# A change to a kernel

A Trainium2 kernel in raw Bass. Each change is traced through the code before it is run; then its result is given, and at the end why.

## The inputs

From the reference program:

~~~python
kernel_name = 'mk_seq_preln_d1_jaxref_r4_629980'
_drawn_inputs = setup_inputs
def setup_inputs(seed: int=0):
    np.random.seed(seed)
    _w = jnp.asarray
    def _L0_attn_setup():
        import jax, jax.numpy as jnp
        import numpy as np
        HID = 512
        HEADS = 16
        HD = HID // HEADS
        EPS = 1e-06
        def _heads(x, b, s):
            return x.reshape(b, s, HEADS, HD).transpose(0, 2, 1, 3)
        key = jax.random.key(seed)
        ks = jax.random.split(key, 9)
        s = 1.0 / np.sqrt(HID)
        return {'hidden_states': jax.random.normal(ks[0], (4, 1024, HID), jnp.float32), 'q_w': jax.random.normal(ks[1], (HID, HID), jnp.float32) * s, 'q_b': jnp.zeros((HID,), jnp.float32), 'k_w': jax.random.normal(ks[2], (HID, HID), jnp.float32) * s, 'k_b': jnp.zeros((HID,), jnp.float32), 'v_w': jax.random.normal(ks[3], (HID, HID), jnp.float32) * s, 'v_b': jnp.zeros((HID,), jnp.float32), 'o_w': jax.random.normal(ks[4], (HID, HID), jnp.float32) * s, 'o_b': jnp.zeros((HID,), jnp.float32)}
    _L0_attn_in = _L0_attn_setup()
    def _L0_ffn_setup():
        import math
        import jax, jax.numpy as jnp
        import numpy as np
        NUM_EXPERTS = 8
        TOP_K = 2
        CAP_FACTOR = 1.25
        D_MODEL = 512
        D_HIDDEN = 2048
        B, S = (4, 512)
        key = jax.random.key(seed)
        ks = jax.random.split(key, 6)
        x = jax.random.normal(ks[0], (B, S, D_MODEL), dtype=jnp.float32)
        gating_w = jax.random.normal(ks[1], (D_MODEL, NUM_EXPERTS), dtype=jnp.float32) * (1.0 / math.sqrt(D_MODEL))
        w1 = jax.random.normal(ks[2], (NUM_EXPERTS, D_MODEL, D_HIDDEN), dtype=jnp.float32) * (1.0 / math.sqrt(D_MODEL))
        b1 = jnp.zeros((NUM_EXPERTS, D_HIDDEN), dtype=jnp.float32)
        w2 = jax.random.normal(ks[3], (NUM_EXPERTS, D_HIDDEN, D_MODEL), dtype=jnp.float32) * (1.0 / math.sqrt(D_HIDDEN))
        b2 = jnp.zeros((NUM_EXPERTS, D_MODEL), dtype=jnp.float32)
        return {'x': x, 'gating_w': gating_w, 'w1': w1, 'b1': b1, 'w2': w2, 'b2': b2}
    _L0_ffn_in = _L0_ffn_setup()
    _d = {'L0_attn_hidden_states': _L0_attn_in['hidden_states'], 'L0_attn_q_w': _L0_attn_in['q_w'], 'L0_attn_q_b': _L0_attn_in['q_b'], 'L0_attn_k_w': _L0_attn_in['k_w'], 'L0_attn_k_b': _L0_attn_in['k_b'], 'L0_attn_v_w': _L0_attn_in['v_w'], 'L0_attn_v_b': _L0_attn_in['v_b'], 'L0_attn_o_w': _L0_attn_in['o_w'], 'L0_attn_o_b': _L0_attn_in['o_b'], 'L0_ffn_gating_w': _L0_ffn_in['gating_w'], 'L0_ffn_w1': _L0_ffn_in['w1'], 'L0_ffn_b1': _L0_ffn_in['b1'], 'L0_ffn_w2': _L0_ffn_in['w2'], 'L0_ffn_b2': _L0_ffn_in['b2']}
    _x0 = _d['L0_attn_hidden_states']
    _d['L0_attn_hidden_states'] = jax.random.normal(jax.random.fold_in(jax.random.key(seed), 1), (4, 1024, 512), dtype=_x0.dtype)
    del _x0
    return _d
def setup_inputs(seed=0):
    import zlib
    import numpy as np
    out = dict(_drawn_inputs(seed))
    spreads = {'L0_attn_q_b': (0.0, 0.685),
     'L0_attn_k_b': (0.0, 0.8),
     'L0_attn_v_b': (0.0, 0.1),
     'L0_attn_o_b': (0.0, 0.1),
     'L0_ffn_b1': (0.0, 0.1),
     'L0_ffn_b2': (0.0, 0.1)}
    factors = {'L0_attn_q_w': 3.376}
    for name, (base, spread) in spreads.items():
        noise = np.random.default_rng([zlib.crc32(name.encode()), seed]).standard_normal(out[name].shape)
        drawn = base * np.exp(spread * noise) if base else spread * noise
        out[name] = jnp.asarray(drawn.astype(out[name].dtype))
    for name, factor in factors.items():
        out[name] = (out[name] * factor).astype(out[name].dtype)
    return out
~~~

## The kernel

This version passes the check below. Parts that the changes do not touch are left out, as marked.

~~~python
from contextlib import ExitStack
import concourse.bass as bass
from concourse import mybir
F32 = mybir.dt.float32
F32R = mybir.dt.float32r
I32 = mybir.dt.int32
ALU = mybir.AluOpType
ACT = mybir.ActivationFunctionType
AX = mybir.AxisListType
P = 128
HEAD_DIM = 32
LN_EPS = 1e-5
Z_EPS = 1e-6
W_EPS = 1e-8
CAPACITY_NUM, CAPACITY_DEN = 5, 4
TOP_K = 2
PAD = 1024
PAD_SLOTS = 512
def moe_block(nc, x_in, wq_t, bq, wk_t, bk, wv_t, bv, wo_t, bo, gate_w, w1, b1, w2, b2, out):
    B, S, D = x_in.shape
    E, _, HID = w1.shape
    T = B * S
    NT = S // P
    KC = D // P
    G = KC
    HPG = P // HEAD_DIM
    CAP = T * TOP_K * CAPACITY_NUM // (E * CAPACITY_DEN)
    STRIDE = CAP + P
    SLOTS = E * STRIDE
    BT = 4
    TT = BT * P
    MC = HID // P
    PAIRS = MC // 2
    HB = S // 512
    R = NT * E
    ROUTE_STEPS = 36 + NT
    TPE = 3
    XRING = 4
    RRING = 3
    QSLOTS = 3
# ... lines 41 to 43 left out
    normed = nc.dram_tensor("normed", [T + PAD, D], F32).ap()
    normed_t = normed[0:T, :].rearrange("(b t p) d -> b t p d", b=B, p=P)
    table = nc.dram_tensor("slot_table", [SLOTS + PAD_SLOTS, 2], F32).ap()
    ctx = ExitStack()
    with ctx:
        def sb(name, shape, dt=F32, scope=ctx):
            return scope.enter_context(nc.sbuf_tensor(name, shape, dt))
        def sem(name):
            return ctx.enter_context(nc.semaphore(name))
        bank = [ctx.enter_context(nc.psum_tensor(f"bank{i}", [P, 512], F32)) for i in range(8)]
# ... lines 54 to 57 left out
        FOURS, EXTRA, BEFORE, PACKED, COUNT = range(5)
# ... lines 59 to 137 left out
        n_ = sem
# ... lines 139 to 174 left out
        NTILES = B * NT
        W = P + HPG
        Z0 = 3 * R
        QC = HB * KC
        N_ATT = B * QC
        MATRICES = "vkqo"
        MATRIX_STEPS = (2, 2, 5, 8)
        STATS, NORM, TURN_X, VK, KV, QUERY = 0, 1, 2, 3, 4, 6
        RESIDUAL, NUM, TURN_A, OUT, TURN_N, LOGIT = 13, 13, 14, 15, 16, 16
        KVD = NT + KV
        ROUTE = NT + LOGIT
        STEPS = NTILES + LOGIT
        LAST_KEYS = NTILES + VK - OUT
        COUNTS, SCATTER = 3, 5
        EARLY_BATCHES = 2
        EARLY_TABLE = (EARLY_BATCHES - 1) * NT + ROUTE + SCATTER + 4
        EARLY_TURN = {EARLY_TABLE + 3: (0, 1), EARLY_TABLE + 4: (2, 3)}
        EARLY_W1 = {EARLY_TABLE - 1: 0, EARLY_TABLE + 5: 1}
        EARLY_W1_AT = {2 * j - 4: j for j in range(2, PAIRS)}
        EARLY_W2_AT = {2 * j - 1: j for j in range(1, PAIRS)}
        def tile_at(t, lag):
            v = t - lag
            return v if 0 <= v < NTILES else None
        def batch_at(t, lag):
            b, rest = divmod(t - lag, NT)
            return b if rest == 0 and 0 <= b < B else None
        def logit_bank(b):
            return bank[5] if b < B - 1 else bank[3]
        def out_bank(v):
            return bank[7] if v < LAST_KEYS else bank[2] if v < NTILES - NT else bank[4]
        def q_slot(half):
            return (half + 1) % QSLOTS
        carrier = n_("carrier")
        planned, plan_ready = n_("planned"), n_("plan_ready")
        def carry(eng):
            eng.sem_inc(carrier, 1)
        def tiles_of(eng, e):
            n = eng.value_load(plan[0:1, slice(e, e + 1) if isinstance(e, int) else bass.ds(e, 1)],
                               min_val=0, max_val=64 * (TPE * E + 1) + 63)
            return (n >> 4) & 3, (n >> 2) & 3, n & 3, n >> 6
        def matrix_half(m, half):
            return stage[:, m % 2, 1024 * half:1024 * (half + 1)].rearrange("p (c d) -> p c d", c=KC // 2)
        def alloc_b():
            names = {}
            def b(name, shape, dt=F32):
                names[name] = sb(name, shape, dt, pb)
            def raw(name, shape):
                with ExitStack() as over:
                    names[name] = sb(name, shape, F32, over)
# ... lines 224 to 227 left out
            b("et_lo", [P, KC, TT], F32R)
            b("xg", [P, BT, D])
            b("h32", [P, 2, TT])
            b("h_hi", [P, 4, TT], F32R)
            b("h_lo", [P, 4, TT], F32R)
            raw("w2_raw", [P, MC, D])
            b("w2_lo", [P, MC, D], F32R)
            b("w2_hi", [P, MC, D], F32R)
            b("ys", [P, BT, D])
            return names
        pa.close()
        nb = alloc_b()
        w1_hi, w1_lo, w2_hi, w2_lo = (nb[k] for k in ("w1_hi", "w1_lo", "w2_hi", "w2_lo"))
        w1_raw, w2_raw = nb["w1_raw"], nb["w2_raw"]
        xg, et_hi, et_lo, h32, h_hi, h_lo = (nb[k] for k in ("xg", "et_hi", "et_lo", "h32", "h_hi", "h_lo"))
        ys = nb["ys"]
        w1_landed = [n_(f"w1_landed{j}") for j in range(PAIRS)]
        w2_landed = [n_(f"w2_landed{j}") for j in range(PAIRS)]
        w1_split_hi, w1_ready = n_("w1_split_hi"), n_("w1_ready")
        w2_split_hi, w2_ready = n_("w2_split_hi"), n_("w2_ready")
        b1_landed, b1_copied = n_("b1_landed"), n_("b1_copied")
        b2_landed = n_("b2_landed")
        tabg_landed, tabs_copied = n_("tabg_landed"), n_("tabs_copied")
        gathered = [n_(f"gathered{i}") for i in range(BT)]
        added = [n_(f"added{i}") for i in range(BT)]
        adds_done = n_("adds_done")
        et_full, et_split_hi, et_ready = n_("et_full"), n_("et_split_hi"), n_("et_ready")
        h_full, h32_done, h_split_hi, h_ready = n_("h_full"), n_("h32_done"), n_("h_split_hi"), n_("h_ready")
        mm2_done = n_("mm2_done")
        y_read, y_done = n_("y_read"), n_("y_done")
        ctx.enter_context(pb)
        h_bank = bank[1:3]
        et_bank = bank[3:5]
        y_bank = [bank[i] for i in (0, 5, 6, 7)]
        LAG = 2
        TURN = 11
        EARLY_NEXT = 13
        W1_AT = {2 * j + 4: j for j in range(6)}
        W2_AT = {2 * j + 7: j for j in range(5)}
        block = ctx.enter_context(nc.Block())
        @block.sync
        def _(sp):
            def load_x(v):
                if v >= XRING:
                    sp.wait_ge(xn_done, v - XRING + 1)
                sp.dma_start(xb[:, v % XRING, :], xrows[v // NT, v % NT]).then_inc(x_landed[v % XRING], 16)
            def load_residual(v):
                if v >= RRING:
                    sp.wait_ge(x1_done, v - RRING + 1)
                sp.dma_start(xr[:, v % RRING, :], xrows[v // NT, v % NT]).then_inc(r_landed[v % RRING], 16)
            def load_matrix(m, w):
                if m >= 2:
                    sp.wait_ge(st_lo, 2 * (m - 1))
                for half in range(2):
                    sp.dma_start(matrix_half(m, half), w[256 * half:256 * (half + 1), :].rearrange("(c p) d -> p c d", p=P)) \
                        .then_inc(st_landed[2 * (m % 2) + half], 16)
            def store_rows(v):
                sp.wait_ge(x1_done, v + 1)
                sp.dma_start(out_t[v // NT, v % NT], x1[:, v % 2, :]).then_inc(x1_stored[v % 2], 16)
                sp.wait_ge(x1n_done, v + 1)
                sp.dma_start(normed_t[v // NT, v % NT], x1n[:, v % 2, :]).then_inc(x1n_stored[v % 2], 16)
            def store_pads():
                sp.wait_ge(dconst_done, 3)
                zeros = zrow[:].unsqueeze(1).to_broadcast([P, PAD // P, D])
                sp.dma_start(normed[T:T + PAD, :].rearrange("(r p) d -> p r d", p=P), zeros).then_inc(zrow_stored, 16)
                sp.dma_start(out[T:T + PAD, :].rearrange("(r p) d -> p r d", p=P), zeros).then_inc(zrow_stored, 16)
                sp.dma_start(table[0:SLOTS, :].rearrange("(p s) c -> p s c", p=P), tabinit[:]).then_inc(tab_stored, 16)
                sp.dma_start(table[SLOTS:SLOTS + PAD_SLOTS, :].rearrange("(p s) c -> p s c", p=P), padinit[:]) \
                    .then_inc(tab_stored, 16)
# ... lines 297 to 309 left out
            def load_w1(e, j):
                w1v = w1[e] if isinstance(e, int) else w1[bass.ds(e, 1)].rearrange("a d h -> (a d) h")
                sp.dma_start(w1_raw[:, :, 256 * j:256 * (j + 1)],
                             w1v[:, 256 * j:256 * (j + 1)].rearrange("(c p) h -> p c h", p=P)) \
                    .then_inc(w1_landed[j], 16)
            def load_w2(e, j):
                w2v = w2[e] if isinstance(e, int) else w2[bass.ds(e, 1)].rearrange("a h d -> (a h) d")
                sp.dma_start(w2_raw[:, 2 * j:2 * j + 2, :],
                             w2v[256 * j:256 * (j + 1), :].rearrange("(c p) d -> p c d", p=P)) \
                    .then_inc(w2_landed[j], 16)
            def load_b2(e):
                b2v = b2[e:e + 1, :] if isinstance(e, int) else b2[bass.ds(e, 1), :]
                sp.dma_start(b2_cur[:], b2v.rearrange("a d -> (a d)").partition_broadcast(P)).then_inc(b2_landed, 16)
            for t in range(1, STEPS):
# ... lines 324 to 333 left out
                if t == NTILES + KV:
                    sp.wait_ge(k_full, NTILES)
                    for j in range(PAIRS):
                        load_w1(0, j)
                    load_b2(0)
# ... lines 339 to 347 left out
            sp.wait_ge(o_full, NTILES)
            for j in range(5, PAIRS):
                load_w2(0, j)
            sp.wait_ge(plan_ready, 1)
            with sp.Fori(0, E - 1) as e:
                _, _, extra, before = tiles_of(sp, e)
                g = before + extra
                for s in range(1, MC + LAG, 2):
                    if s < MC:
                        sp.wait_ge(h_full, MC * g + s + 1)
                        carry(sp)
                        load_w1(e + 1, s // 2)
                    if s > LAG:
                        sp.wait_ge(mm2_done, MC * g + s - LAG + 1 + 4)
                        carry(sp)
                        load_w2(e + 1, s // 2 - 1)
                sp.wait_ge(y_read, BT * (g + 1) + 1)
                carry(sp)
                load_b2(e + 1)
        @block.gpsimd
        def _(pool):
# ... lines 369 to 391 left out
            def norm_scale(v, done, var, tmp_, out_, step_done, ready):
                pool.wait_ge(done, v + 1)
                nc.gpsimd.tensor_scalar(tmp_, var, LN_EPS, None, ALU.add).then_inc(step_done, 1)
                pool.wait_ge(step_done, v + 1)
                nc.gpsimd.tensor_tensor(out_, tmp_, nhalf[:], ALU.pow).then_inc(ready, 1)
            def load_table(e, t):
                at_ = (slice(e, e + 1) if isinstance(e, int) else bass.ds(e, 1),
                       slice(t, t + 1) if isinstance(t, int) else bass.ds(t, 1))
                first = pool.value_load(rows[0:1, at_[0], at_[1], 0], min_val=0, max_val=SLOTS + PAD_SLOTS - 3 * P)
                last = pool.value_load(rows[0:1, at_[0], at_[1], 1], min_val=0, max_val=SLOTS + PAD_SLOTS - P)
                carry(pool)
                nc.gpsimd.dma_start(tab_g[:, 0:3, :], table[bass.ds(first, 3 * P), :].rearrange("(h p) c -> p h c", p=P)) \
                    .then_inc(tabg_landed, 16)
                nc.gpsimd.dma_start(tab_g[:, 3, :], table[bass.ds(last, P), :]).then_inc(tabg_landed, 16)
            def gather(g):
                pool.wait_ge(tabg_landed, 32 * (g + 1))
                pool.wait_ge(et_full, KC * g + 1)
                carry(pool)
                for h in range(BT):
                    nc.gpsimd.indirect_dma_start(
                        out=xg[:, h, :], out_offset=None, in_=normed,
                        in_offset=bass.IndirectOffsetOnAxis(ap=tab_g[:, h, 0:1].bitcast(I32), axis=0),
                    ).then_inc(gathered[h], 16)
            def keep_table(g):
                for h in range(BT):
                    pool.wait_ge(gathered[h], 16 * (g + 1))
                carry(pool)
                nc.gpsimd.tensor_copy(tab_s[:], tab_g[:]).then_inc(tabs_copied, 1)
                pool.wait_ge(tabs_copied, g + 1)
            def add_rows(g):
                pool.wait_ge(y_done, BT * (g + 1))
                carry(pool)
                for h in range(BT):
                    nc.gpsimd.indirect_dma_start(
                        out=out, out_offset=bass.IndirectOffsetOnAxis(ap=tab_s[:, h, 0:1].bitcast(I32), axis=0),
                        in_=ys[:, h, :], in_offset=None, compute_op=ALU.add,
                    ).then_inc(added[h], 16)
                for h in range(BT):
                    pool.wait_ge(added[h], 16 * (g + 1))
                pool.sem_inc(adds_done, 1)
            pool.sem_inc(adds_done, 1)
            def scatter(b, c, first):
                pool.wait_ge(rec_done, TOP_K * b + c + 1)
                for i in range(first, first + NT // 2):
                    nc.gpsimd.indirect_dma_start(
                        out=table, out_offset=bass.IndirectOffsetOnAxis(ap=slot_i[:, c, i:i + 1], axis=0),
                        in_=rec[:, c, i, :], in_offset=None, bounds_check=SLOTS - 1, oob_is_err=False,
                    ).then_inc(scattered[(NT * c + i) % 4], 16)
            def scatter_landed(b):
                for q in range(4):
                    pool.wait_ge(scattered[q], 16 * (TOP_K * NT // 4) * (b + 1))
                pool.sem_inc(recs_free, 1)
            for t in range(STEPS):
                v = tile_at(t, RESIDUAL)
                if v is not None:
                    if v == 0:
                        pool.wait_ge(small_landed, 80)
                    pool.wait_ge(r_landed[v % RRING], 16 * (v // RRING + 1))
                    nc.gpsimd.tensor_tensor(xr[:, v % RRING, :], xr[:, v % RRING, :], bob[:], ALU.add) \
                        .then_inc(bo_added, 1)
                v = tile_at(t, OUT)
# ... lines 453 to 469 left out
                if t == EARLY_TABLE + 1:
# ... lines 471 to 475 left out
                    pool.wait_ge(tabg_landed, 32)
                    for h in range(BT):
                        nc.gpsimd.indirect_dma_start(
                            out=xg[:, h, :], out_offset=None, in_=normed[0:EARLY_BATCHES * S, :],
# ... lines 480 to 486 left out
            for c in range(TOP_K):
                for first in (0, NT // 2):
                    scatter(B - 1, c, first)
            scatter_landed(B - 1)
            for i in range(2):
# ... lines 492 to 499 left out
            def expert(e):
                _, _, extra, before = tiles_of(pool, e)
                with pool.Fori(0, TPE - 1) as t:
                    with pool.If(t < extra):
                        load_table(e, t + 1)
                        gather(before + t + 1)
                        add_rows(before + t)
                        keep_table(before + t + 1)
                load_table(e + 1, 0)
                gather(before + extra + 1)
                add_rows(before + extra)
                keep_table(before + extra + 1)
# ... lines 512 to 514 left out
        def _(act):
            def matrix_hi(m):
                for half in range(2):
                    act.wait_ge(st_landed[2 * (m % 2) + half], 16 * (m // 2 + 1))
                    nc.scalar.activation(whi[MATRICES[m]][:, 2 * half:2 * half + 2, :], matrix_half(m, half), ACT.Copy) \
                        .then_inc(st_hi, 1)
            act.sem_inc(h32_done, 2)
            def split_hi(src, dst, done):
                nc.scalar.activation(dst, src[:].rearrange("p (c t) -> p c t", c=KC), ACT.Copy).then_inc(done, 1)
            def w1_split(e, j):
                act.wait_ge(w1_landed[j], 16 * e + 16)
                nc.scalar.activation(w1_hi[:, :, 256 * j:256 * (j + 1)], w1_raw[:, :, 256 * j:256 * (j + 1)], ACT.Copy) \
                    .then_inc(w1_split_hi, 1)
            def w2_split(e, j):
                act.wait_ge(w2_landed[j], 16 * e + 16)
                nc.scalar.activation(w2_hi[:, 2 * j:2 * j + 2, :], w2_raw[:, 2 * j:2 * j + 2, :], ACT.Copy) \
                    .then_inc(w2_split_hi, 1)
            def rows_hi(g, k):
                act.wait_ge(et_full, KC * g + k + 2)
                src = h_bank[k % 2] if isinstance(g, int) and g == 0 else et_bank[k % 2]
                nc.scalar.activation(et_hi[:, k, :], src[:], ACT.Copy).then_inc(et_split_hi, 1)
            def y_weight(g, h):
                act.wait_ge(tabs_copied, g + 1)
                act.wait_ge(y_read, BT * g + h + 2)
                nc.scalar.activation(ys[:, h, :], ys[:, h, :], ACT.Copy, scale=tab_s[:, h, 1:2]).then_inc(y_done, 1)
            def b1_load(e, before):
                src = b1_all[:, e, :] if isinstance(e, int) else b1_all[:, bass.ds(e, 1), :].rearrange("p a c -> p (a c)")
                act.wait_ge(h32_done, MC * before + 2)
                carry(act)
                nc.scalar.activation(b1_cur[:], src, ACT.Copy).then_inc(b1_copied, 1)
                act.wait_ge(b1_copied, e + 1)
                carry(act)
            def relu(g, mm):
                act.wait_ge(h_full, MC * g + mm + 1)
                act.wait_ge(h_ready, MC * g + mm + 1)
                nc.scalar.activation(h32[:, mm % 2, :], h_bank[mm % 2][:], ACT.Relu, bias=b1_cur[:, mm:mm + 1]) \
                    .then_inc(h32_done, 1)
            def tile(e, g, final, last):
                split = final and not last
                for mm in range(4, MC):
                    relu(g, mm)
                    if split and mm in W1_AT:
                        w1_split(e + 1, W1_AT[mm])
                    if split and mm in W2_AT:
                        w2_split(e + 1, W2_AT[mm])
                tile_end(e, g, split, last)
            def tile_end(e, g, split, last):
                act.wait_ge(h_full, MC * (g + 1))
                rows_hi(g + 1, 0)
                rows_hi(g + 1, 1)
                rows_hi(g + 1, 2)
                rows_hi(g + 1, 3)
                if split:
                    b1_load(e + 1, g + 1)
                    w1_split(e + 1, 6)
                    w2_split(e + 1, 5)
                for h in range(BT):
                    y_weight(g, h)
                if last:
                    return
                relu(g + 1, 0)
                if split:
# ... lines 577 to 584 left out
            for t in range(STEPS):
# ... lines 586 to 626 left out
                if r is not None:
                    act.wait_ge(q_full, r + 1)
                    if r == 0:
                        act.wait_ge(bq_ready, 2)
                    else:
                        act.wait_ge(qp_done, r)
                    nc.scalar.activation(qe[:], bank[1][:], ACT.Relu, scale=-1.0, bias=bq_neg[:, r % KC:r % KC + 1]) \
# ... lines 634 to 641 left out
            def early_weights(mm):
                if mm in EARLY_W1_AT:
                    w1_split(0, EARLY_W1_AT[mm])
                if mm in EARLY_W2_AT:
                    w2_split(0, EARLY_W2_AT[mm])
# ... lines 647 to 659 left out
            early_weights(1)
            for mm in range(2, MC):
                relu(0, mm)
                early_weights(mm)
            act.wait_ge(plan_ready, 1)
            tile_end(0, 0, False, False)
            def expert(e, last):
                _, _, extra, before = tiles_of(act, e)
                with act.Fori(0, TPE - 1) as t:
                    with act.If(t < extra):
                        tile(e, before + t, False, False)
                tile(e, before + extra, True, last)
            with act.Fori(0, E - 1) as e:
                expert(e, False)
            expert(E - 1, True)
        @block.vector
        def _(dve):
            ve_ = nc.vector
            dve.sem_inc(h_ready, 2)
            dve.sem_inc(y_read, 1)
            dve.sem_inc(et_ready, 1)
            ve_.memset(ones[:], 1.0)
            ve_.memset(zrow[:], 0.0).then_inc(dconst_done, 1)
# ... lines 683 to 700 left out
            def matrix_lo(m):
                for half in range(2):
                    two = slice(2 * half, 2 * half + 2)
                    dve.wait_ge(st_hi, 2 * m + half + 1)
                    ve_.tensor_tensor(wlo[MATRICES[m]][:, two, :], matrix_half(m, half),
                                      whi[MATRICES[m]][:, two, :].bitcast(F32), ALU.subtract).then_inc(st_lo, 1)
            def split_lo(src, dst, hi, done):
                ve_.tensor_tensor(dst, src[:].rearrange("p (c t) -> p c t", c=KC), hi.bitcast(F32),
                                  ALU.subtract).then_inc(done, 1)
            def w1_lo_part(e, j):
                dve.wait_ge(w1_split_hi, PAIRS * e + j + 1)
                cols = slice(256 * j, 256 * (j + 1))
                ve_.tensor_tensor(w1_lo[:, :, cols], w1_raw[:, :, cols], w1_hi[:, :, cols].bitcast(F32),
                                  ALU.subtract).then_inc(w1_ready, 1)
            def w2_lo_part(e, j):
                dve.wait_ge(w2_split_hi, PAIRS * e + j + 1)
                two = slice(2 * j, 2 * j + 2)
                ve_.tensor_tensor(w2_lo[:, two, :], w2_raw[:, two, :], w2_hi[:, two, :].bitcast(F32),
                                  ALU.subtract).then_inc(w2_ready, 1)
            def rows_lo(g, k):
                dve.wait_ge(et_split_hi, KC * g + k + 1)
                src = h_bank[k % 2] if isinstance(g, int) and g == 0 else et_bank[k % 2]
                ve_.tensor_tensor(et_lo[:, k, :], src[:], et_hi[:, k, :].bitcast(F32), ALU.subtract) \
                    .then_inc(et_ready, 1)
            def y_bias(e, g):
                dve.wait_ge(b2_landed, 16 * (e + 1))
                dve.wait_ge(adds_done, g + 1)
                for h in range(BT):
                    dve.wait_ge(mm2_done, MC * (g + 1) + 4)
                    ve_.tensor_tensor(ys[:, h, :], y_bank[h][:], b2_cur[:], ALU.add).then_inc(y_read, 1)
            def hidden(g, mm):
                v = MC * g + mm
                dve.wait_ge(h32_done, v + 3)
                dve.wait_ge(mm2_done, v + 1)
                ve_.tensor_copy(h_hi[:, mm % 4, :], h32[:, mm % 2, :]).then_inc(h_split_hi, 1)
                dve.wait_ge(h_split_hi, v + 1)
                ve_.tensor_tensor(h_lo[:, mm % 4, :], h32[:, mm % 2, :], h_hi[:, mm % 4, :].bitcast(F32),
                                  ALU.subtract).then_inc(h_ready, 1)
            def tile(e, g, final, last):
                split = final and not last
                for mm in range(4, MC):
                    hidden(g, mm)
                    if split and mm in W1_AT:
                        w1_lo_part(e + 1, W1_AT[mm])
                    if split and mm in W2_AT:
                        w2_lo_part(e + 1, W2_AT[mm])
                tile_end(e, g, split, last)
            def tile_end(e, g, split, last):
                rows_lo(g + 1, 0)
                rows_lo(g + 1, 1)
                rows_lo(g + 1, 2)
                rows_lo(g + 1, 3)
                if split:
                    w1_lo_part(e + 1, 6)
                    w2_lo_part(e + 1, 5)
                y_bias(e, g)
                if last:
                    return
                hidden(g + 1, 0)
                if split:
# ... lines 761 to 768 left out
            def normalize_x(v):
                dve.wait_ge(rstd_done, v + 1)
                if v >= 2:
                    dve.wait_ge(xt_full, v - 1)
                ve_.tensor_scalar(xn[:, v % 2, :], xb[:, v % XRING, :], mv[:, v % 2, 0:1], rstd[:, v % 2:v % 2 + 1],
                                  ALU.subtract, ALU.mult).then_inc(xn_done, 1)
            def statistics(v):
                dve.wait_ge(x_landed[v % XRING], 16 * (v // XRING + 1))
                if v >= 2:
                    dve.wait_ge(xn_done, v - 1)
                ve_.bn_stats(stats[:, v % 2, :], xb[:, v % XRING, :]).then_inc(stats_done, 1)
                dve.wait_ge(stats_done, v + 1)
                ve_.bn_aggr(mv[:, v % 2, :], stats[:, v % 2, :]).then_inc(mv_done, 1)
# ... lines 782 to 813 left out
            def normalize_x1(v):
                dve.wait_ge(rstd2_done, v + 1)
                if v >= 2:
                    dve.wait_ge(x1n_stored[v % 2], 16 * (v // 2))
                    dve.wait_ge(nt_full, v - 1)
                ve_.tensor_scalar(x1n[:, v % 2, :], x1[:, v % 2, :], mv2[:, 0:1], rstd2[:], ALU.subtract,
                                  ALU.mult).then_inc(x1n_done, 1)
            def keys(v):
                dve.wait_ge(k_full, v + 1)
                if v >= 1:
                    dve.wait_ge(kp_done, v)
                ve_.tensor_tensor(kt[:], bank[1][:], bkb[:], ALU.add).then_inc(kt_done, 1)
            def keys_mapped(v):
                dve.wait_ge(ke_done, v + 1)
                if v >= 2:
                    dve.wait_ge(kv_acc, v - 1)
                ve_.scalar_tensor_tensor(out=kp[:, v % 2, :], in0=kt[:], scalar=1.0, in1=ke[:],
                                         op0=ALU.add, op1=ALU.max).then_inc(kp_done, 1)
            def queries_mapped(r):
                dve.wait_ge(qe_done, r + 1)
                half = r // KC
                if half >= QSLOTS:
                    dve.wait_ge(num_full, 4 * (half - QSLOTS + 1))
                ve_.scalar_tensor_tensor(out=qp[:, q_slot(half), r % KC, :], in0=bank[1][:],
                                         scalar=bq_one[:, r % KC:r % KC + 1], in1=qe[:], op0=ALU.add,
                                         op1=ALU.max).then_inc(qp_done, 1)
            def attention(v):
                dve.wait_ge(num_full, v + 1)
                sides = ((bank[6][:, 0:(G - 1) * W], slice(0, G - 1)), (bank[5][:, Z0:Z0 + W], slice(G - 1, G)))
                for src, gs in sides:
                    ve_.tensor_scalar(zi[:, 0, gs, :], src.rearrange("p (g c) -> p g c", c=W)[:, :, P:W], Z_EPS,
# ... lines 845 to 852 left out
                for src, gs in sides:
                    ng = gs.stop - gs.start
                    ins = ve_.tensor_tensor(
                        at[:, v % 2, P * gs.start:P * gs.stop].rearrange("p (g h c) -> p g h c", h=HPG, c=HEAD_DIM),
                        src.rearrange("p (g c) -> p g c", c=W)[:, :, 0:P].rearrange("p g (h c) -> p g h c", h=HPG),
                        zi[:, 1, gs, :].unsqueeze(3).to_broadcast([P, ng, HPG, HEAD_DIM]), ALU.mult)
                ins.then_inc(at_done, 1)
            PARTS = (1, 6, 8, NT + 4, 9, 8)
            def stepper(b, part):
                k = [ROUTE_STEPS * b + sum(PARTS[:part]), 0]
                def step(ins):
                    k[1] += 1
                    ins.then_inc(route, 1)
                    dve.wait_ge(route, k[0] + k[1])
                return step, k
            def col(c):
                return m[:, c, :]
            def wide(ap):
                return ap.unsqueeze(2).to_broadcast([P, NT, E])
            efw = ef[:].unsqueeze(1).to_broadcast([P, NT, E])
            def read_logits(b):
                dve.wait_ge(lg_full, NT * (b + 1))
                ve_.tensor_copy(lg[:], logit_bank(b)[:, 0:R].rearrange("p (t e) -> p t e", e=E)).then_inc(lg_read, 1)
                dve.wait_ge(lg_read, b + 1)
            def read_counts(b):
                dve.wait_ge(cum_full, b + 1)
                ve_.tensor_copy(cums[:].rearrange("p a r -> p (a r)"), logit_bank(b)[:, R:3 * R]).then_inc(cum_read, 1)
                dve.wait_ge(cum_read, b + 1)
            def route_logits(b):
                step, k = stepper(b, 0)
                step(ve_.tensor_reduce(col(RM), lg[:], AX.X, ALU.max))
                ve_.tensor_tensor(gt[:], lg[:], wide(col(RM)), ALU.subtract).then_inc(lg_exp_in, 1)
                assert k[1] == PARTS[0]
            def choose(step, c):
                step(ve_.tensor_reduce(col(G1 + c), gt[:], AX.X, ALU.max))
                step(ve_.tensor_tensor(tmp[:], gt[:], wide(col(G1 + c)), ALU.not_equal))
                step(ve_.scalar_tensor_tensor(out=tmp[:], in0=tmp[:], scalar=float(E), in1=efw, op0=ALU.mult,
                                              op1=ALU.add))
            def route_gates(b):
                step, k = stepper(b, 1)
                dve.wait_ge(lg_exp, b + 1)
                step(ve_.tensor_reduce(col(RS), gt[:], AX.X, ALU.add))
                step(ve_.reciprocal(col(WS), col(RS)))
                step(ve_.tensor_tensor(gt[:], gt[:], wide(col(WS)), ALU.mult))
                choose(step, 0)
                assert k[1] == PARTS[1]
            def route_choices(b):
                step, k = stepper(b, 2)
                step(ve_.tensor_reduce(col(I1), tmp[:], AX.X, ALU.min))
                step(ve_.tensor_tensor(oh[:, 0], efw, wide(col(I1)), ALU.is_equal))
                step(ve_.scalar_tensor_tensor(out=gt[:], in0=oh[:, 0], scalar=-2.0, in1=gt[:], op0=ALU.mult,
                                              op1=ALU.add))
                choose(step, 1)
                step(ve_.tensor_reduce(col(I1), tmp[:], AX.X, ALU.min))
                step(ve_.tensor_tensor(oh[:, 1], efw, wide(col(I1)), ALU.is_equal))
                ve_.tensor_tensor(cnt[:], oh[:, 0], oh[:, 1], ALU.add).then_inc(cnt_done, 1)
                assert k[1] == PARTS[2]
# ... lines 910 to 939 left out
            def first_records(b):
                route_records(b, 0)
            def second_records(b):
                route_records(b, 1)
            for t in range(STEPS):
                v = tile_at(t, TURN_X)
                if v is not None:
                    cols = slice(P * (v % NT), P * (v % NT + 1))
                    dve.wait_ge(xt_hi_done, v + 1)
                    split_lo(bank[0], xt_lo[:, :, cols], xt_hi[:, :, cols], xt_lo_done)
# ... lines 950 to 1005 left out
            def early_weights(mm):
                if mm in EARLY_W1_AT:
                    w1_lo_part(0, EARLY_W1_AT[mm])
                if mm in EARLY_W2_AT:
                    w2_lo_part(0, EARLY_W2_AT[mm])
# ... lines 1011 to 1031 left out
            k = [0]
            def planning(ins):
                k[0] += 1
                ins.then_inc(planned, 1)
                dve.wait_ge(planned, k[0])
            rows_of = plan_f[:, COUNT, 0:E]
# ... lines 1038 to 1043 left out
            planning(ve_.memset(fours, -3.0))
            for blocks, test in ((3, ALU.is_gt), (4, ALU.is_le), (6, ALU.is_gt), (7, ALU.is_gt), (8, ALU.is_le),
                                 (8, ALU.is_le), (9, ALU.is_gt)):
                planning(ve_.scalar_tensor_tensor(out=fours, in0=rows_of, scalar=float(blocks * P), in1=fours,
                                                  op0=test, op1=ALU.add))
            for blocks in (4, 8):
                planning(ve_.scalar_tensor_tensor(out=extra, in0=rows_of, scalar=float(blocks * P), in1=extra,
                                                  op0=ALU.is_gt, op1=ALU.add))
            for e in range(E):
# ... lines 1053 to 1069 left out
            dve.wait_ge(plan_ready, 1)
            for mm in range(6, MC):
                hidden(0, mm)
                early_weights(mm)
            tile_end(0, 0, False, False)
            def expert(e, last):
                _, _, extra_, before = tiles_of(dve, e)
                with dve.Fori(0, TPE - 1) as t:
                    with dve.If(t < extra_):
                        tile(e, before + t, False, False)
                tile(e, before + extra_, True, last)
            with dve.Fori(0, E - 1) as e:
                expert(e, False)
            expert(E - 1, True)
        @block.tensor
        def _(pe):
            mm_ = nc.tensor.matmul
            pe.sem_inc(mm2_done, 4)
            pe.sem_inc(et_full, 1)
            pe.wait_ge(const_done, 3)
            pe.wait_ge(dconst_done, 3)
            def product(out_, left, right, n, first=True, last=True):
                for c in range(n):
                    lh, ll = left(c)
                    rh, rl = right(c)
                    mm_(out_, lh, rh, start=(first and c == 0), stop=False)
                    mm_(out_, lh, rl, start=False, stop=False)
                    ins = mm_(out_, ll, rh, start=False, stop=(last and c == n - 1))
                return ins
            def turn(dst, src):
                for c in range(KC):
                    ins = nc.tensor.transpose(dst[:, P * c:P * (c + 1)], src[:, P * c:P * (c + 1)], ident[:])
                return ins
            def rows_turned(g, k0):
                if k0 == 0:
                    for h in range(BT):
                        pe.wait_ge(gathered[h], 16 * (g + 1))
                pe.wait_ge(et_ready, KC * g + k0 + 1)
                for k in (k0, k0 + 1):
                    for h in range(BT):
                        ins = nc.tensor.transpose(et_bank[k % 2][:, P * h:P * (h + 1)], xg[:, h, P * k:P * (k + 1)],
                                                  ident[:])
                    ins.then_inc(et_full, 1)
            def rows_turned_early(k):
                if k == 0:
                    for h in range(BT):
                        pe.wait_ge(gathered[h], 16)
                    pe.wait_ge(qp_done, N_ATT)
                    pe.wait_ge(x1_done, NTILES - NT)
                if k >= 2:
                    pe.wait_ge(et_ready, k)
                for h in range(BT):
                    ins = nc.tensor.transpose(h_bank[k % 2][:, P * h:P * (h + 1)], xg[:, h, P * k:P * (k + 1)], ident[:])
                ins.then_inc(et_full, 1)
            def first_layer(e, g, s, blocks):
                if s % 2 == 0:
                    pe.wait_ge(w1_ready, PAIRS * e + s // 2 + 1)
                pe.wait_ge(h32_done, MC * g + s + 1)
                if s == 0:
                    pe.wait_ge(et_ready, KC * g + KC + 1)
                cols = slice(P * s, P * (s + 1))
                product(h_bank[s % 2][:, 0:P * blocks], lambda k: (w1_hi[:, k, cols], w1_lo[:, k, cols]),
                        lambda k: (et_hi[:, k, 0:P * blocks], et_lo[:, k, 0:P * blocks]), KC).then_inc(h_full, 1)
            def second_layer(e, g, n, blocks):
                if n % 2 == 0:
                    pe.wait_ge(w2_ready, PAIRS * e + n // 2 + 1)
                pe.wait_ge(h_ready, MC * g + n + 3)
                if n == 0:
                    pe.wait_ge(y_read, BT * g + 1)
                for h in range(blocks):
                    toks = slice(P * h, P * (h + 1))
                    ins = product(y_bank[h][:], lambda k: (h_hi[:, n % 4, toks], h_lo[:, n % 4, toks]),
                                  lambda k: (w2_hi[:, n, :], w2_lo[:, n, :]), 1, first=(n == 0), last=(n == MC - 1))
                ins.then_inc(mm2_done, 1)
            def tile(e, g, blocks):
                for s in range(MC + LAG):
                    if s < MC:
                        first_layer(e, g, s, blocks)
                    if s == TURN:
                        rows_turned(g + 1, 0)
                    if s >= LAG:
                        second_layer(e, g, s - LAG, blocks)
                    if s == MC:
                        rows_turned(g + 1, 2)
            def counts(b):
                pe.wait_ge(cnt_done, b + 1)
                c2 = cnt[:].rearrange("p t e -> p (t e)")
                mm_(logit_bank(b)[:, R:2 * R], upper[:], c2, start=True, stop=True)
                mm_(logit_bank(b)[:, 2 * R:3 * R], ones[:], c2, start=True, stop=True).then_inc(cum_full, 1)
            def routing_bank(t, cums_before):
                if t > NUM:
                    pe.wait_ge(at_done, min(NTILES, t - NUM))
                if t >= ROUTE:
                    pe.wait_ge(lg_read, min(B - 1, (t - ROUTE) // NT + 1))
                if cums_before >= ROUTE + COUNTS:
                    pe.wait_ge(cum_read, min(B - 1, (cums_before - ROUTE - COUNTS) // NT + 1))
            for t in range(STEPS):
                v = tile_at(t, VK)
                if v is not None:
                    toks = slice(P * (v % NT), P * (v % NT + 1))
                    rows_ = lambda k: (xt_hi[:, k, toks], xt_lo[:, k, toks])
                    pe.wait_ge(st_lo, 2)
                    pe.wait_ge(xt_lo_done, v + 1)
                    if v >= 1:
                        pe.wait_ge(v_done, v)
                    product(bank[2][:], rows_, lambda k: (whi["v"][:, k, :], wlo["v"][:, k, :]), KC).then_inc(v_full, 1)
                b = batch_at(t, ROUTE + COUNTS)
                if b is not None:
                    routing_bank(t, t - 1)
                    counts(b)
                v = tile_at(t, TURN_X)
                if v is not None:
# ... lines 1182 to 1188 left out
                if v is not None:
# ... lines 1190 to 1194 left out
                    if v >= NTILES - NT:
                        pe.wait_ge(kvd_done, 2 * B)
                    product(out_bank(v)[:], lambda k: (at_hi[:, v % 2, k, :], at_lo[:, v % 2, k, :]),
                            lambda k: (whi["o"][:, k, :], wlo["o"][:, k, :]), KC).then_inc(o_full, 1)
                v = tile_at(t, TURN_N)
                if v is not None:
# ... lines 1201 to 1206 left out
                if v is not None:
# ... lines 1208 to 1211 left out
                    elif v >= 1:
                        pe.wait_ge(kt_done, v)
                    product(bank[1][:], rows_, lambda k: (whi["k"][:, k, :], wlo["k"][:, k, :]), KC).then_inc(k_full, 1)
                v = tile_at(t, TURN_A)
                if v is not None:
# ... lines 1217 to 1222 left out
                if t == NTILES + LOGIT - 1:
                    first_layer(0, 0, 1, BT)
                v = tile_at(t, LOGIT)
                if v is not None:
# ... lines 1227 to 1234 left out
                    for k in range(KC):
                        ins = mm_(logit_bank(b)[:, E * i:E * (i + 1)], nt[:, k, :], gw[:, k, :], start=(k == 0),
                                  stop=(k == KC - 1))
                    ins.then_inc(lg_full, 1)
                v = tile_at(t, NUM)
                if v is not None:
# ... lines 1241 to 1245 left out
                    for g in range(G):
                        q_ = qp[:, q_slot(half), g, P * (v % 4):P * (v % 4 + 1)]
                        dst = bank[6][:, W * g:W * (g + 1)] if g < G - 1 else bank[5][:, Z0:Z0 + W]
                        ins = mm_(dst, q_, kvd[:, b % 2, g, :], start=True, stop=True)
                    ins.then_inc(num_full, 1)
                v = tile_at(t, KV)
                if v is not None:
# ... lines 1253 to 1256 left out
                        pe.wait_ge(kvd_done, 2 * (v // NT))
                    for g in range(G):
                        dst = bank[3 + g // 2][:, (P + 1) * (g % 2):(P + 1) * (g % 2 + 1)]
                        ins = mm_(dst, kp[:, v % 2, P * g:P * (g + 1)], vx[:, v % 2, g, :],
                                  start=(i == 0 and g % 2 == 0), stop=(i == NT - 1), skip_group_check=True)
                    ins.then_inc(kv_acc, 1)
                r = tile_at(t, QUERY)
                if r is not None:
                    o, h = r % KC, (r // KC) % HB
                    pe.wait_ge(st_lo, 6)
                    pe.wait_ge(xt_lo_done, 4 * (r // KC) + 4)
                    pe.wait_ge(kt_done, min(NTILES, t - VK + 1))
                    if r >= 1:
                        pe.wait_ge(qp_done, r)
                    product(bank[1][:], lambda k: (whi["q"][:, k, P * o:P * (o + 1)], wlo["q"][:, k, P * o:P * (o + 1)]),
                            lambda k: (xt_hi[:, k, 512 * h:512 * (h + 1)], xt_lo[:, k, 512 * h:512 * (h + 1)]),
                            KC).then_inc(q_full, 1)
                for k in EARLY_TURN.get(t, ()):
                    rows_turned_early(k)
                if t == NTILES + LOGIT - 2:
                    first_layer(0, 0, 0, BT)
            for s in range(2, MC + LAG):
                if s < MC:
                    first_layer(0, 0, s, BT)
                if s == EARLY_NEXT:
                    pe.wait_ge(cum_read, B)
                    rows_turned(1, 0)
                second_layer(0, 0, s - LAG, BT)
                if s == 3:
                    counts(B - 1)
                if s == MC:
                    rows_turned(1, 2)
            pe.wait_ge(plan_ready, 1)
            with pe.Fori(0, E) as e:
                fours, threes, _, before = tiles_of(pe, e)
                with pe.Fori(0, 2) as t:
                    with pe.If(t < fours):
                        tile(e, before + t, BT)
                with pe.Fori(0, TPE) as t:
                    with pe.If(t < threes):
                        tile(e, before + fours + t, BT - 1)
_INS = ["hidden_states", "q_w", "q_b", "k_w", "k_b", "v_w", "v_b", "o_w", "o_b"]
_FFN = ["gating_w", "w1", "b1", "w2", "b2"]
def kernel(**inputs):
    import numpy as _np
    import concourse.bacc as _bacc
    from concourse import mybir as _mybir
    from concourse.bass_utils import run_bass_kernel_spmd as _run
    nc = _bacc.Bacc("TRN2", target_bir_lowering=False, num_devices=1)
    arrays, args = {}, []
    for name in [f"L0_attn_{n}" for n in _INS] + [f"L0_ffn_{n}" for n in _FFN]:
        a = _np.asarray(inputs[name])
        if name in ("L0_attn_q_w", "L0_attn_k_w", "L0_attn_v_w", "L0_attn_o_w"):
            a = a.T
        a = _np.ascontiguousarray(a)
        arrays[f"{name}_dram"] = a
        args.append(nc.dram_tensor(f"{name}_dram", a.shape, _mybir.dt.from_np(a.dtype), kind="ExternalInput").ap())
    x = inputs["L0_attn_hidden_states"]
    b, s, d = x.shape
    out = nc.dram_tensor("out_dram", (b * s + PAD, d), _mybir.dt.float32, kind="ExternalOutput").ap()
    moe_block(nc, *args, out)
    r = _run(nc, [arrays], core_ids=[0])
    return r.results[0]["out_dram"][0:b * s].reshape(b, s, d)
~~~

## The check

Each version is built for the chip and then run in the instruction-level simulator with its race detector on. The run must end, and the outputs must be finite and agree with the reference within bounds. A version can fail by a data race, a semaphore race, a deadlock, NaN or inf, wrong values, a read of memory that it has not written, or a refusal by the build. The simulator fills memory that was never written with NaN and refuses most reads of bytes that still belong to an earlier tile. The race detector takes semaphore waits and drains, with what follows from them, as order. Queue order serves between TensorE's matmuls and transposes, except in the row-tile case below; on another engine it does not order a compute instruction's write after an earlier compute instruction's read, whatever the distance. It also counts as data races, when nothing orders them, two engines on one PSUM bank and 32-partition quadrant, reads included; two matmuls from different row tiles of one tiling mode into one bank and quadrant; and two Pool instructions in which different Q7 cores both read or both write the same 16 partitions, the cores being counted from each operand's start partition. A wait on an engine's compute instruction covers its earlier compute instructions. Most reads of SBUF or PSUM bytes last written under another tensor's name are refused, padding included.

## Change 1, to the kernel above

~~~diff
--- before.py
+++ after.py
@@ -253,7 +253,7 @@
         adds_done = n_("adds_done")
         et_full, et_split_hi, et_ready = n_("et_full"), n_("et_split_hi"), n_("et_ready")
         h_full, h32_done, h_split_hi, h_ready = n_("h_full"), n_("h32_done"), n_("h_split_hi"), n_("h_ready")
-        mm2_done = n_("mm2_done")
+        mm2_done, y_full = n_("mm2_done"), n_("y_full")
         y_read, y_done = n_("y_read"), n_("y_done")
         ctx.enter_context(pb)
         h_bank = bank[1:3]
@@ -419,9 +419,9 @@
                 nc.gpsimd.tensor_copy(tab_s[:], tab_g[:]).then_inc(tabs_copied, 1)
                 pool.wait_ge(tabs_copied, g + 1)
             def add_rows(g):
-                pool.wait_ge(y_done, BT * (g + 1))
-                carry(pool)
                 for h in range(BT):
+                    pool.wait_ge(y_done, BT * g + h + 1)
+                    carry(pool)
                     nc.gpsimd.indirect_dma_start(
                         out=out, out_offset=bass.IndirectOffsetOnAxis(ap=tab_s[:, h, 0:1].bitcast(I32), axis=0),
                         in_=ys[:, h, :], in_offset=None, compute_op=ALU.add,
@@ -726,7 +726,7 @@
                 dve.wait_ge(b2_landed, 16 * (e + 1))
                 dve.wait_ge(adds_done, g + 1)
                 for h in range(BT):
-                    dve.wait_ge(mm2_done, MC * (g + 1) + 4)
+                    dve.wait_ge(y_full, BT * g + h + 1)
                     ve_.tensor_tensor(ys[:, h, :], y_bank[h][:], b2_cur[:], ALU.add).then_inc(y_read, 1)
             def hidden(g, mm):
                 v = MC * g + mm
@@ -1130,6 +1130,10 @@
                 cols = slice(P * s, P * (s + 1))
                 product(h_bank[s % 2][:, 0:P * blocks], lambda k: (w1_hi[:, k, cols], w1_lo[:, k, cols]),
                         lambda k: (et_hi[:, k, 0:P * blocks], et_lo[:, k, 0:P * blocks]), KC).then_inc(h_full, 1)
+            def block_product(n, h):
+                toks = slice(P * h, P * (h + 1))
+                return product(y_bank[h][:], lambda k: (h_hi[:, n % 4, toks], h_lo[:, n % 4, toks]),
+                               lambda k: (w2_hi[:, n, :], w2_lo[:, n, :]), 1, first=(n == 0), last=(n == MC - 1))
             def second_layer(e, g, n, blocks):
                 if n % 2 == 0:
                     pe.wait_ge(w2_ready, PAIRS * e + n // 2 + 1)
@@ -1137,20 +1141,26 @@
                 if n == 0:
                     pe.wait_ge(y_read, BT * g + 1)
                 for h in range(blocks):
-                    toks = slice(P * h, P * (h + 1))
-                    ins = product(y_bank[h][:], lambda k: (h_hi[:, n % 4, toks], h_lo[:, n % 4, toks]),
-                                  lambda k: (w2_hi[:, n, :], w2_lo[:, n, :]), 1, first=(n == 0), last=(n == MC - 1))
+                    ins = block_product(n, h)
                 ins.then_inc(mm2_done, 1)
+            def second_layer_end(e, g, blocks):
+                pe.wait_ge(w2_ready, PAIRS * e + PAIRS)
+                pe.wait_ge(h_ready, MC * g + MC + 2)
+                for h in range(blocks):
+                    block_product(MC - 2, h)
+                    block_product(MC - 1, h).then_inc(y_full, 1 if h < blocks - 1 else BT - blocks + 1)
+                pe.sem_inc(mm2_done, 2)
             def tile(e, g, blocks):
                 for s in range(MC + LAG):
                     if s < MC:
                         first_layer(e, g, s, blocks)
                     if s == TURN:
                         rows_turned(g + 1, 0)
-                    if s >= LAG:
+                    if LAG <= s < MC:
                         second_layer(e, g, s - LAG, blocks)
                     if s == MC:
                         rows_turned(g + 1, 2)
+                        second_layer_end(e, g, blocks)
             def counts(b):
                 pe.wait_ge(cnt_done, b + 1)
                 c2 = cnt[:].rearrange("p t e -> p (t e)")
@@ -1281,11 +1291,13 @@
                 if s == EARLY_NEXT:
                     pe.wait_ge(cum_read, B)
                     rows_turned(1, 0)
-                second_layer(0, 0, s - LAG, BT)
+                if s < MC:
+                    second_layer(0, 0, s - LAG, BT)
                 if s == 3:
                     counts(B - 1)
                 if s == MC:
                     rows_turned(1, 2)
+                    second_layer_end(0, 0, BT)
             pe.wait_ge(plan_ready, 1)
             with pe.Fori(0, E) as e:
                 fours, threes, _, before = tiles_of(pe, e)
~~~

### Trace

1. The diff, hunk by hunk.
- Hunk 1 adds the semaphore `y_full`.
- Hunk 2, `add_rows`: one `y_done` wait and one `carry` per block `h`; touches `ys`, `tab_s`, `out`, `added[h]`.
- Hunk 3, `y_bias`: VectorE waits on `y_full` per block instead of `mm2_done`; touches `y_bank[h]` (banks 0, 5, 6, 7), `ys`, `y_read`.
- Hunk 4 factors out `block_product`.
- Hunk 5 adds `second_layer_end`: steps 14 and 15 block by block, `y_full` on the matmul, `pe.sem_inc(mm2_done, 2)`; `tile` calls it after `rows_turned(g + 1, 2)`.
- Hunk 6 does the same for the early tile 0.

2. Constants. MC = 16, PAIRS = 8, BT = 4, KC = 4, LAG = 2. `mm2_done` starts at 4, `h_ready` at 2, `y_read` at 1, `adds_done` at 1.

3. Is `y_full` counted to match its waits? With `blocks` = 4 the increments are 1, 1, 1, and `BT - blocks + 1` = 1. With `blocks` = 3 they are 1, 1, 2. Each tile adds 4. Tile 0 waits 1, 2, 3, 4; a three-block tile g = 5 moves 20 to 21, 22, 24 against waits 21, 22, 23, 24, and waits 23 and 24 are both first met by the last increment. All increments sit on matmuls, which the Trainium skill, page "TensorE: Matmul & The Clock Gate", states complete in program order. The counts agree.

4. Do banks collide in `y_bias`? VectorE reads bank 0 at `y_full` 1 while TensorE writes bank 5, then 6, then 7. Each bank's last write is the matmul carrying its increment. In a three-block tile bank 7 is not written and keeps the previous tile's sums. The next tile's first write waits `pe.wait_ge(y_read, BT * g + 1)`, which covers all four reads.

5. Inputs of `second_layer_end`. `h_ready >= MC*g + 18` means hidden 15 of tile g is done (2 + 16), which covers 14. `w2_ready >= 8e + 8` is pair 7, rows 14 and 15 of `w2_hi`/`w2_lo`, the same value the old n = 14 call used. `start` is false for both steps and each bank holds one group, so the interleave leaves the sums as they were.

6. Can the move behind `rows_turned(g + 1, 2)` hang? That call waits `et_ready >= 4(g+1) + 3`, that is `rows_lo(g + 1, 1)`. VectorE reaches it after `hidden(g, 15)`, which needs `mm2_done >= 16g + 16`. That value is 4 + 16g + 12, reached by n = 11 at s = 13, ahead of the wait. ScalarE's `rows_hi(g + 1, 0..1)` needs only the s = 11 turn and `h_full`. In tile 0, `early_weights(15)` splits W2 pair 7 at mm = 13 and needs no late TensorE work. No cycle forms from the printed waits.

7. The total of `mm2_done` per tile is 14 + 2 = 16, unchanged. The last two counts change their source: `pe.sem_inc(mm2_done, 2)` is not attached to a matmul. The Trainium skill, page "PSUM — Partial Sum Buffer", warns that a sequencer-only increment waits for earlier instructions to be dispatched, not completed. So 16g + 19 and 16g + 20 say nothing about the matmuls of steps 14 and 15. The waiters of those values follow.

8. The sync engine. At s = 17, `sp.wait_ge(mm2_done, MC * g + s - LAG + 1 + 4)` is 16g + 20, then `load_w2(e + 1, 7)` writes `w2_raw[:, 14:16, :]`. `w2_raw` is allocated by `raw`, whose scope closes at once, so the next tensor, `w2_lo`, lies over the same bytes; the wait exists to keep the DMA behind TensorE's reads of `w2_lo` rows 14 and 15. Those reads are `mm_(out_, lh, rl, ...)` inside `block_product(14, h)` and `block_product(15, h)`. For expert 0 with last tile g, the sync engine's other waits are `h_full >= 16g + 16` at s = 15 and `mm2_done >= 16g + 18` at s = 15, both on matmuls issued before `second_layer_end`. The `y_read` wait comes after the load. The DMA write and the 24 or 32 matmul reads are therefore linked only by the detached increment. Should the detector let that increment cover earlier TensorE work, this closes; by the stated hardware rule it does not.

9. A count in step 8: four blocks × two steps × one `rl` read is 8 reads of `w2_lo` (6 in a three-block tile); 24 is the number of matmuls. The finding stands.

10. VectorE's `hidden`. `dve.wait_ge(mm2_done, v + 1)` reaches 16g + 19 at `hidden(g + 1, 2)` and 16g + 20 at `hidden(g + 1, 3)`, which overwrite `h_hi[:, 2]`, `h_hi[:, 3]` read by steps 14 and 15. In `tile_end`, `y_bias(e, g)` precedes `hidden(g + 1, 0)` and waits `y_full >= 4g + 4`, the tile's last matmul, so these writes are ordered through `y_full`. The rest of `tile_end` is left out.

11. The waits on the detached count. `hidden(g + 1, 4)` waits 16g + 21, met by n = 0 of the next tile, a matmul increment. The `sem_inc` of 2 can fire before the n = 13 matmul's increment (16g + 18) lands, since that matmul may still be in flight in principle; in practice `rows_turned(g + 1, 2)` and the `h_ready` wait lie between, but neither waits on n = 13. Then the wait for 16g + 18 can be met by different increments: the sync engine's s = 15 wait ahead of `load_w2(e + 1, 6)`. A semaphore race is possible here.

12. `add_rows`. `y_done` rises by one per `y_weight(g, h)`, so block h waits for its own scaling: tile 0 waits 1 to 4, tile 3 waits 13 to 16. `tab_s` is written by `keep_table` and waited on by `tabs_copied`. The four accumulating DMAs of one tile were already in flight together and name one expert's distinct tokens, apart from pad rows set up in lines left out; the next tile's adds follow the `added[h]` waits. ScalarE writes `ys[:, h + 1]` while the DMA reads `ys[:, h]`, disjoint bytes.

13. Weighing. Counts, banks and accumulation hold, and no hang shows. Two faults come from `pe.sem_inc(mm2_done, 2)`. The semaphore ambiguity of step 11 is met first in time if flagged, but depends on how a sequencer increment behind a matmul increment is judged; the passing code's `pe.sem_inc(mm2_done, 4)` precedes all matmuls and settles nothing. The unordered DMA write over `w2_lo` rows 14 and 15 in step 8 exists on every schedule at the end of expert 0. The forecast is a data race there, with a semaphore race on `mm2_done` as the second reading.

Verdict before the run: it fails with a data race (chance of passing: 12 in 100).

### Result

The version read memory that it had not written, or went out of bounds.

~~~text
RuntimeError: Attempt to read data for sbuf tensor w2_lo (id: 98) accessed memory that's potentially conflicting with
  - w2_raw (line 50, 
~~~

## Trying a fix

Step 8 found it: the refused read of `w2_lo` is TensorE's, over bytes that `load_w2` wrote as `w2_raw`; the message is cut after `line 50`. A repair can put `pe.sem_inc(mm2_done, 2)` behind the completed matmuls, which also closes step 11; its one printed place serves both callers.

~~~diff
--- before.py
+++ after.py
@@ -1150,4 +1150,5 @@
                     block_product(MC - 2, h)
                     block_product(MC - 1, h).then_inc(y_full, 1 if h < blocks - 1 else BT - blocks + 1)
+                pe.wait_ge(y_full, BT * g + BT)
                 pe.sem_inc(mm2_done, 2)
             def tile(e, g, blocks):
~~~

Each tile adds 4 to `y_full`, so `BT * g + BT` is reached only by its last matmul, with four blocks or three. The increment of 2 then follows every read of `w2_lo` and the n = 13 increment. The wait needs only matmuls already issued, so no cycle arises. The remaining risk is a fault in the per-block `y_full` or `y_done` waits that the first refusal hid; both counts agree on paper. Chance of passing: 83 in 100.

The patched version passed the check.

The pass bears out the cause: with the count of 2 behind the wait on `y_full`, the refused read is gone. The patch cures the fault and keeps the per-block waits of `y_bias` and `add_rows`. It gives up one overlap: TensorE issues nothing past `second_layer_end` until the tile's last matmul has completed. Step 11's ambiguity was not tested alone, and the patched version was not run on a chip.

## Why change 1 failed

The Trainium skill, page "PSUM — Partial Sum Buffer", states that a semaphore operation run by the sequencer waits only for earlier instructions to be dispatched, not completed. In the original kernel the last matmul of step 15 itself raised `mm2_done` to 16g + 20, so `load_w2(e + 1, 7)` followed every read of `w2_lo`.

By that rule a chip is exposed too: matmuls could take the next expert's raw weights as the low part (not run).

The trace in hindsight. Step 8 found the cause; step 13 misnamed the failure: "The forecast is a data race there". It assumed that an unordered write and read are always reported as a race. The DMA writes under `w2_raw` and the matmul reads under `w2_lo`, so the check's rule on bytes last written under another tensor's name applies as soon as the load lands first. No step compared the time of that load with the 24 matmuls (18 in a three-block tile) that could still be queued.

Step 6 has a slip: W2 pair 7 is split by `early_weights(13)`, since 2·7 − 1 = 13, not by `early_weights(15)`. Its "s = 11 turn" holds only for tiles after tile 0; tile 0 turns the next tile's first rows at s = 13, by `EARLY_NEXT`. That turn is still issued before `rows_turned(1, 2)`, so the step's finding of no cycle stands. Step 8's "24 or 32 matmul reads" is wrong as well; step 9 corrects it to 8 reads of `w2_lo`, or 6 in a three-block tile.

Step 11's ambiguity on `mm2_done` was not what the run reported. The patched version closes it by the same wait: the matmul that completes the `y_full` count comes after the n = 13 matmul in program order, so 16g + 18 is reached before the increment of 2.

To carry over. When a change moves a completion count from a matmul to a standalone `sem_inc`, list every waiter of those values and what each one overwrites. Where the released write goes to a tensor that shares bytes with the one still being read, the check may refuse a read under another name instead of reporting a race.
